# A change to a kernel

A Trainium2 kernel in Tile. Each change is traced through the code before it is run; then its result is given, and at the end why.

## The inputs

From the reference program:

~~~python
kernel_name = 'mk_adj_preln_d2_adj_128_641b36'
def setup_inputs(seed: int = 0):
    np.random.seed(seed)
    _w = jnp.asarray
    def _rec_inputs():
        import jax
        import jax.numpy as jnp
        _gk = jax.random.key(seed)
        x = -0.003407 + 1.001 * jax.random.normal(jax.random.fold_in(_gk, 1), (3327, 128), jnp.float32)
        _a = jax.random.bernoulli(jax.random.fold_in(_gk, 2), 0.00961827, (3327, 3327))
        _a = jnp.logical_or(_a, jnp.swapaxes(_a, -1, -2))
        _a = jnp.logical_or(_a, jnp.eye(3327, dtype=bool))
        _af = _a.astype(jnp.float32)
        _af = _af * jax.random.uniform(jax.random.fold_in(_gk, 3), (3327, 3327), jnp.float32, 0.05, 1)
        adj = _af
        return x, adj
    x, adj = _rec_inputs()
    def _L0_gnn_setup():
        import jax, jax.numpy as jnp
        import numpy as np
        N = 1024
        IN_DIM = 128
        OUT_DIM = 128
        HEADS = 4
        def _gatv2_head(x, A_shape, w1, w2, a, Wlin):
            x1 = x @ w1
            x2 = x @ w2
            E = jax.nn.leaky_relu(x1[:, None, :] + x2[None, :, :], negative_slope=0.01)
            s = E @ a
            s = jnp.tanh(s / 8.0) * 8.0
            s = jnp.exp(s) * A_shape
            s = s / jnp.sum(s, axis=-1, keepdims=True)
            out = s @ x @ Wlin.T
            return jax.nn.leaky_relu(out, negative_slope=0.01)
        key = jax.random.key(seed)
        ks = jax.random.split(key, 7)
        x = jax.random.normal(ks[0], (N, IN_DIM), dtype=jnp.float32)
        A_shape = jax.random.uniform(ks[1], (N, N), dtype=jnp.float32)
        w1 = jax.random.normal(ks[2], (HEADS, IN_DIM, OUT_DIM), dtype=jnp.float32)
        w2 = jax.random.normal(ks[3], (HEADS, IN_DIM, OUT_DIM), dtype=jnp.float32)
        a = jax.random.normal(ks[4], (HEADS, OUT_DIM), dtype=jnp.float32)
        Wlin = jax.random.normal(ks[5], (HEADS, OUT_DIM, IN_DIM), dtype=jnp.float32) * (1.0 / np.sqrt(IN_DIM))
        w = jax.random.normal(ks[6], (OUT_DIM * HEADS, OUT_DIM), dtype=jnp.float32)
        return {'x': x, 'A_shape': A_shape, 'w1': w1, 'w2': w2, 'a': a, 'Wlin': Wlin, 'w': w}
    _L0_gnn_all = _L0_gnn_setup()
    _L0_gnn_in = {k: v for k, v in _L0_gnn_all.items() if k in ('w1', 'w2', 'a', 'Wlin', 'w', )}
    del _L0_gnn_all
    def _L1_gnn_setup():
        import jax, jax.numpy as jnp
        import numpy as np
        N = 8192
        IN_DIM = 128
        OUT_DIM = 128
        EDGE_P = 0.002
        key = jax.random.key(seed)
        k1, k2, k3, k4 = jax.random.split(key, 4)
        H = jax.random.normal(k1, (N, IN_DIM), dtype=jnp.float32)
        A = (jax.random.uniform(k2, (N, N)) < EDGE_P).astype(jnp.float32)
        limit = np.sqrt(6.0 / (IN_DIM + OUT_DIM)).astype(np.float32)
        W = jax.random.uniform(k3, (OUT_DIM, IN_DIM), minval=-limit, maxval=limit, dtype=jnp.float32)
        bound = 1.0 / np.sqrt(IN_DIM)
        b = jax.random.uniform(k4, (OUT_DIM,), minval=-bound, maxval=bound, dtype=jnp.float32)
        return {'H': H, 'A': A, 'W': W, 'b': b}
    _L1_gnn_all = _L1_gnn_setup()
    _L1_gnn_in = {k: v for k, v in _L1_gnn_all.items() if k in ('W', 'b', )}
    del _L1_gnn_all
    return {
        "x": x,
        "adj": adj,
        "L0_gnn_w1": _L0_gnn_in["w1"],
        "L0_gnn_w2": _L0_gnn_in["w2"],
        "L0_gnn_a": _L0_gnn_in["a"],
        "L0_gnn_Wlin": _L0_gnn_in["Wlin"],
        "L0_gnn_w": _L0_gnn_in["w"],
        "L1_gnn_W": _L1_gnn_in["W"],
        "L1_gnn_b": _L1_gnn_in["b"],
    }
~~~

## The kernel

This version passes the check below. Parts that the changes do not touch are left out, as marked.

~~~python
from contextlib import ExitStack
import concourse.bass as bass
import concourse.tile as tile
from concourse import mybir
from concourse.bass import ds
from concourse.masks import make_identity
from concourse._compat import with_exitstack
F32 = mybir.dt.float32
AF = mybir.ActivationFunctionType
OP = mybir.AluOpType
AX = mybir.AxisListType
PSUM = bass.MemoryType.PSUM
P = 128
SLOPE = 0.01
CAP = 8.0
EPS = 1e-5
BANK = 512
def _inv_sqrt(nc, pool, out, v):
    shape = list(v.shape)
    root = pool.tile(shape, F32, name="is_root")
    nc.scalar.activation(root, v, AF.Sqrt)
    r = pool.tile(shape, F32, name="is_r")
    nc.vector.reciprocal(r, root)
    q = pool.tile(shape, F32, name="is_q")
    nc.vector.tensor_mul(q, r, r)
    nc.vector.tensor_mul(q, q, v)
    nc.vector.tensor_scalar(q, q, -0.5, 1.5, op0=OP.mult, op1=OP.add)
    nc.vector.tensor_mul(out, r, q)
def _norm_relu(nc, pool, out, x):
    _, nb, d = x.shape
    big = [P, nb, d]
    tot = pool.tile([P, nb], F32, name="ln_tot")
    nc.vector.tensor_reduce(tot, x, AX.X, OP.add)
    mean = pool.tile([P, nb], F32, name="ln_mean")
    nc.vector.tensor_scalar(mean, tot, 1.0 / d, None, op0=OP.mult)
    nc.vector.tensor_sub(out, x, mean[:, :, None].to_broadcast(big))
    sq = pool.tile(big, F32, name="ln_sq")
    nc.scalar.activation(sq, out, AF.Square)
    sqs = pool.tile([P, nb], F32, name="ln_sqs")
    nc.vector.tensor_reduce(sqs, sq, AX.X, OP.add)
    var = pool.tile([P, nb], F32, name="ln_var")
    nc.vector.tensor_scalar(var, sqs, 1.0 / d, EPS, op0=OP.mult, op1=OP.add)
    rstd = pool.tile([P, nb], F32, name="ln_rstd")
    _inv_sqrt(nc, pool, rstd, var)
    nc.vector.scalar_tensor_tensor(out, out, 0.0, rstd[:, :, None].to_broadcast(big), op0=OP.max, op1=OP.mult)
SLOTS = 32
EXTRA = 40
HALF = 64
OVT = 3
ROW = 198
FEAT = 64
WORK = 133
def _dense_layer0(tc, nc, x, adj, w1, w2, a, wlin, w, x_sb, ident):
    NP, D = x.shape
    H = w1.shape[0]
    NB = NP // P
    BIG = [P, NB, D]
    parts, at = [], 0
# ... lines 59 to 62 left out
    x_v = x.rearrange("(b p) d -> p b d", p=P)
    for lo in range(0, NB, 13):
        hi = min(NB, lo + 13)
        nc.sync.dma_start(x_sb[:, lo:hi, :], x_v[:, lo:hi, :])
    with ExitStack() as l0:
        res = l0.enter_context(tc.tile_pool(name="d_res", bufs=1))
        h_sb = res.tile(BIG, F32, name="d_h")
        hT = res.tile([P, NP], F32, name="d_hT")
        x2T = res.tile([P, H, NP], F32, name="d_x2T")
        w1_sb = res.tile([P, H, D], F32, name="d_w1")
        wlinT = res.tile([P, H, D], F32, name="d_wlinT")
        w_sb = res.tile([P, H, D], F32, name="d_w")
        aT = res.tile([P, H], F32, name="d_aT")
        lin = res.tile([P, H, P], F32, name="d_lin")
        sel = res.tile([P, H, 63], F32, name="d_sel")
        nc.scalar.dma_start(w1_sb, w1.rearrange("h k d -> k h d"))
        nc.scalar.dma_start(w_sb, w.rearrange("(h k) d -> k h d", k=P))
        with tc.tile_pool(name="d_pre", bufs=1) as pre, tc.tile_pool(
            name="d_pre_ps", bufs=4, space=PSUM
        ) as pre_ps:
            w2_sb = pre.tile([P, H, D], F32, name="d_w2")
            nc.scalar.dma_start(w2_sb, w2.rearrange("h k d -> k h d"))
            wlin_sb = pre.tile([P, H, D], F32, name="d_wlin")
            nc.scalar.dma_start(wlin_sb, wlin.rearrange("h o d -> o h d"))
            a_sb = pre.tile([H, D], F32, name="d_a")
            nc.scalar.dma_start(a_sb, a)
            pt = pre_ps.tile([P, H, P], F32, name="d_pre_t")
# ... lines 90 to 92 left out
            pt = pre_ps.tile([P, H, P], F32, name="d_pre_t")
# ... lines 94 to 99 left out
            for b0 in range(0, NB, 4):
                n = min(4, NB - b0)
                pt = pre_ps.tile([P, 4, P], F32, name="d_pre_t")
# ... lines 103 to 105 left out
                for h in range(H):
                    px = pre_ps.tile([P, BANK], F32, name="d_pre_x")
                    nc.tensor.matmul(px[:, :n * P], w2_sb[:, h, :], hT[:, b0 * P:(b0 + n) * P], start=True, stop=True)
                    nc.scalar.copy(x2T[:, h, b0 * P:(b0 + n) * P], px[:, :n * P])
        blk = l0.enter_context(tc.tile_pool(name="d_blk", bufs=1))
        rpool = l0.enter_context(tc.tile_pool(name="d_rpool", bufs=4))
        spool = l0.enter_context(tc.tile_pool(name="d_spool", bufs=2))
        tpool = l0.enter_context(tc.tile_pool(name="d_tpool", bufs=2))
        ps_sc = l0.enter_context(tc.tile_pool(name="d_ps_sc", bufs=2, space=PSUM))
        ps_tr = l0.enter_context(tc.tile_pool(name="d_ps_tr", bufs=1, space=PSUM))
        ps_acc = l0.enter_context(tc.tile_pool(name="d_ps_acc", bufs=1, space=PSUM))
        x_flat = x_sb.rearrange("p b d -> p (b d)")
        with tc.For_i(0, NB, 1) as ib:
            adjb = blk.tile([P, NP], F32, name="d_adjb")
            nc.sync.dma_start(adjb, adj[ds(ib * P, P), :])
            hTb = blk.tile([P, P], F32, name="d_hTb")
            nc.vector.tensor_copy(hTb, hT[:, ds(ib * P, P)])
            pu = ps_tr.tile([P, H, P], F32, name="d_tr")
            for h in range(H):
                nc.tensor.matmul(pu[:, h, :], w1_sb[:, h, :], hTb, start=True, stop=True)
            x1T = blk.tile([P, H, P], F32, name="d_x1T")
            nc.vector.tensor_copy(x1T, pu)
            pp = ps_acc.tile([P, P], F32, name="d_acc")
            for h in range(H):
                nc.tensor.matmul(pp[:, h:h + 1], x1T[:, h, :], aT[:, h:h + 1], start=True, stop=True)
            bias = blk.tile([P, H], F32, name="d_bias")
            nc.vector.tensor_scalar(bias, pp[:, :H], SLOPE / CAP, None, op0=OP.mult)
            outT = blk.tile([P, H, P], F32, name="d_outT")
            for h in range(H):
                s = spool.tile([P, NP], F32, name="d_s")
                for c0, width in parts:
                    chunks = [(o, min(BANK, width - o)) for o in range(0, width, BANK)]
                    ps = ps_sc.tile([P, 3, BANK], F32, name="d_ps")
                    for c, (o, n) in enumerate(chunks):
                        nc.tensor.matmul(ps[:, c, :n], lin[:, h, :], x2T[:, h, c0 + o:c0 + o + n], start=True, stop=False)
                    for m in range(32):
                        rs = []
                        for g in range(4):
                            r = rpool.tile([P, 3 * BANK - 256], F32, name="d_r")
# ... lines 145 to 164 left out
                tot = tpool.tile([P, 1], F32, name="d_tot")
                nc.vector.scalar_tensor_tensor(s, s, 1.0, adjb, op0=OP.mult, op1=OP.mult, accum_out=tot)
                inv = tpool.tile([P, 1], F32, name="d_inv")
                nc.vector.reciprocal(inv, tot)
                pa = ps_acc.tile([P, P], F32, name="d_acc")
                for j0 in range(0, NB, 4):
                    n = min(4, NB - j0)
                    pt = ps_tr.tile([P, 4, P], F32, name="d_tr")
                    for k in range(n):
                        nc.tensor.transpose(pt[:, k, :], s[:, (j0 + k) * P:(j0 + k + 1) * P], ident)
                    sT = tpool.tile([P, 4, P], F32, name="d_sT")
# ... lines 176 to 178 left out
                aggT = tpool.tile([P, P], F32, name="d_aggT")
                nc.vector.tensor_copy(aggT, pa)
                po = ps_tr.tile([P, 4, P], F32, name="d_tr")
                nc.tensor.matmul(po[:, 0, :], aggT, wlinT[:, h, :], start=True, stop=True)
                o1 = tpool.tile([P, P], F32, name="d_o1")
                nc.vector.tensor_scalar(o1, po[:, 0, :], inv, None, op0=OP.mult)
                o2 = tpool.tile([P, P], F32, name="d_o2")
                nc.vector.scalar_tensor_tensor(o2, o1, SLOPE, o1, op0=OP.mult, op1=OP.max)
                pq = ps_tr.tile([P, 4, P], F32, name="d_tr")
                nc.tensor.transpose(pq[:, 0, :], o2, ident)
                nc.vector.tensor_copy(outT[:, h, :], pq[:, 0, :])
            py = ps_acc.tile([P, P], F32, name="d_acc")
            for h in range(H):
                nc.tensor.matmul(py, outT[:, h, :], w_sb[:, h, :], start=(h == 0), stop=(h == H - 1))
            nc.vector.tensor_add(x_flat[:, ds(ib * P, P)], x_flat[:, ds(ib * P, P)], py)
def _sparse_layer0(tc, nc, x, adj, w1, w2, a, wlin, w, x_sb, deg, flag, ident):
    NP, D = x.shape
    H = w1.shape[0]
    NB = NP // P
    BIG = [P, NB, D]
    SEG = NP // 64
    NT = 32
    NG = 9
    NTAB = 2
    with ExitStack() as l0:
        res = l0.enter_context(tc.tile_pool(name="res", bufs=1))
        dram = l0.enter_context(tc.tile_pool(name="dram", bufs=1, space=bass.MemoryType.DRAM))
        tables = [dram.tile([2 * (NP + 1), ROW], F32, name=f"table{k}") for k in range(NTAB)]
        hT_d = dram.tile([P, NP], F32, name="hT_d")
        w1_sb = res.tile([P, H, D], F32, name="w1_sb")
        w2_sb = res.tile([P, H, D], F32, name="w2_sb")
        wlinT = res.tile([P, H, D], F32, name="wlinT")
        w_sb = res.tile([P, H, D], F32, name="w_sb")
        sel = res.tile([P, H, 63], F32, name="sel")
        p_all = res.tile([P, NB, 2 * H], F32, name="p_all")
        code = res.tile([P, NP], mybir.dt.uint16, name="code")
        iota_e = res.tile([P, 2 * OVT * P], F32, name="iota_e")
        epos = res.tile([P, 2 * OVT], F32, name="epos")
        tmask = res.tile([P, 16], F32, name="tmask")
        modsel = res.tile([P, P], F32, name="modsel")
        qmask = res.tile([P, 8], F32, name="qmask")
        hoff = res.tile([P, 2], F32, name="hoff")
        ones = res.tile([P, P], F32, name="ones")
        lower = res.tile([P, P], F32, name="lower")
        rowid = res.tile([P, 1], F32, name="rowid")
# ... lines 224 to 241 left out
        pa = l0.enter_context(tc.tile_pool(name="pa", bufs=1))
        pb = l0.enter_context(tc.tile_pool(name="pb", bufs=2))
        pat = l0.enter_context(tc.tile_pool(name="pat", bufs=2))
        ph = l0.enter_context(tc.tile_pool(name="ph", bufs=2))
        pr = l0.enter_context(tc.tile_pool(name="pr", bufs=2))
        pv = l0.enter_context(tc.tile_pool(name="pv", bufs=1))
        ps_tr = l0.enter_context(tc.tile_pool(name="ps_tr", bufs=2, space=PSUM))
        ps_z = l0.enter_context(tc.tile_pool(name="ps_z", bufs=3, space=PSUM))
        ps_s = l0.enter_context(tc.tile_pool(name="ps_s", bufs=1, space=PSUM))
        ps_m = l0.enter_context(tc.tile_pool(name="ps_m", bufs=1, space=PSUM))
        ps_a = l0.enter_context(tc.tile_pool(name="ps_a", bufs=1, space=PSUM))
        class Blk:
            pass
        def load(b):
            blks[b].adjb = pa.tile([P, NP], F32, name="adjb")
            nc.sync.dma_start(blks[b].adjb, adj[b * P:(b + 1) * P, :])
        def prep(b, k):
            adjb = blks[b].adjb
            hTb = pb.tile([P, P], F32, name="hTb")
            nc.sync.dma_start(hTb, hT_d[:, b * P:(b + 1) * P])
            csum = pb.tile([P, 4], F32, name="csum")
            nc.scalar.activation(adjb, adjb, AF.Copy, accum_out=deg[:, b:b + 1])
            yield
            tab = tables[b % NTAB]
            k.tab = tab
            tab_v = [tab[t0:t0 + NP, :HALF].rearrange("(b p) c -> p b c", p=P) for t0 in (0, NP + 1)]
            def tables_step(j0):
                n = min(4, NB - j0)
                pt = ps_tr.tile([P, 4, P], F32, name="tr")
                for q in range(n):
                    nc.tensor.transpose(pt[:, q, :], adjb[:, (j0 + q) * P:(j0 + q + 1) * P], ident)
                at = pat.tile([P, 4, P], F32, name="at")
                nc.scalar.copy(at[:, :n, :], pt[:, :n, :])
                for hb in range(2):
                    nc.sync.dma_start(tab_v[hb][:, j0:j0 + n, :], at[:, :n, HALF * hb:HALF * hb + HALF])
            cand = pb.tile([P, 2, 256], F32, name="cand", bufs=1)
            tab_at = 0
            codes = None
            part = NP // 4
            for sgm in range(64):
                if sgm % 32 == 0:
                    codes = pa.tile([P, 2, part], mybir.dt.uint16, name="codes")
                    for i in range(2):
                        c0 = (sgm // 16 + i) * part
                        nc.vector.scalar_tensor_tensor(codes[:, i], adjb[:, c0:c0 + part], 0.0, code[:, c0:c0 + part],
                                                       op0=OP.not_equal, op1=OP.mult, accum_out=csum[:, sgm // 16 + i:sgm // 16 + i + 1])
                        yield
                nc.vector.max(cand[:, sgm // 32, 8 * (sgm % 32):8 * (sgm % 32) + 8],
                              codes.rearrange("p a b -> p (a b)")[:, sgm % 32 * SEG:(sgm % 32 + 1) * SEG])
                if sgm % 8 == 7:
                    yield
                if sgm % 8 == 3 and tab_at < NB:
                    tables_step(tab_at)
                    tab_at += 4
            while tab_at < NB:
                tables_step(tab_at)
                tab_at += 4
# ... lines 299 to 301 left out
            lists = pb.tile([P, 64 + 48], F32, name="lists")
            k.lists = lists
            for c in range(2):
                for r in range(SLOTS // 8):
                    top = lists[:, SLOTS * c + 8 * r:SLOTS * c + 8 * r + 8]
                    nc.vector.max(top, cand[:, c, :])
                    nc.vector.match_replace(out=cand[:, c, :], in_to_replace=top, in_values=cand[:, c, :], imm_value=0.0)
                    yield
            lq = pb.tile([P, 4, 8, 16], F32, name="lq", bufs=1)
            nc.vector.tensor_tensor(lq, modsel.rearrange("p (q s) -> p q s", q=8)[:, None].to_broadcast([P, 4, 8, 16]),
                                    lists[:, :64].rearrange("p (c s) -> p c s", c=4)[:, :, None, :].to_broadcast([P, 4, 8, 16]), OP.mult)
            yield
            yield
            pm = ps_m.tile([P, BANK], F32, name="pm")
            for c in range(4):
                nc.tensor.matmul(pm[:, 16 * c:16 * c + 16], lq[:, c].rearrange("p q s -> p (q s)"), tmask, start=True, stop=True)
            idx = pb.tile([P, 2, 4, 8], mybir.dt.int32, name="idx")
# ... lines 319 to 332 left out
            some = pb.tile([P, EXTRA], F32, name="some")
            cnt = pb.tile([P, 1], F32, name="cnt")
# ... lines 335 to 340 left out
            pm = ps_m.tile([P, BANK], F32, name="pm")
            nc.tensor.matmul(pm[:, :1], lower, cnt, start=True, stop=True)
            nc.vector.tensor_add(ext[:, 40:41], pm[:, :1], hoff[:, :1])
            end = pb.tile([P, 1], F32, name="end")
            nc.vector.tensor_add(end, cnt, ext[:, 40:41])
            yield
            lsum = pb.tile([P, 1], F32, name="lsum")
            nc.vector.tensor_reduce(lsum, lists[:, :64 + EXTRA], AX.X, OP.add)
            miss = pb.tile([P, 1], F32, name="miss")
# ... lines 350 to 355 left out
            oi = pb.tile([P, 2 * OVT * P], F32, name="oi")
# ... lines 357 to 362 left out
            pm = ps_m.tile([P, BANK], F32, name="pm")
# ... lines 364 to 366 left out
            ex = pb.tile([P, 2 * OVT, 48], F32, name="ex")
            nc.scalar.copy(ex, ex_ps)
            yield
            rel = pb.tile([P, 2 * OVT], F32, name="rel")
            nc.vector.tensor_sub(rel, epos, ex[:, :, 40])
            big = [P, 2 * OVT, EXTRA]
            hit = pb.tile(big, F32, name="lq", bufs=1)
# ... lines 374 to 376 left out
            hits = pb.tile([P, 2 * OVT], F32, name="hits")
            nc.vector.tensor_reduce(hits, hit, AX.X, OP.add)
            idxo = pb.tile([P, 2, OVT], mybir.dt.int32, name="idxo")
# ... lines 380 to 385 left out
            pm = ps_m.tile([P, BANK], F32, name="pm")
            nc.tensor.matmul(pm, hTb, w1_sb.rearrange("p h d -> p (h d)"), start=True, stop=True)
            x1b = pb.tile([P, H * D], F32, name="x1b")
            nc.scalar.copy(x1b, pm)
            yield
            pm = ps_m.tile([P, BANK], F32, name="pm")
            for h in range(H):
                nc.tensor.matmul(pm[:, h * P:(h + 1) * P], w1_sb[:, h, :], hTb, start=True, stop=True)
            x1n = pb.tile([P, H, P], F32, name="x1n")
            nc.scalar.activation(x1n, pm[:, :H * P].rearrange("p (h i) -> p h i", h=H), AF.Copy, scale=-1.0)
            pmx = pb.tile([P, 16, H], F32, name="pmx")
# ... lines 397 to 400 left out
            pm = ps_m.tile([P, BANK], F32, name="pm")
            nc.tensor.matmul(pm[:, :16 * H], modsel, pmx.rearrange("p t h -> p (t h)"), start=True, stop=True)
            pex = pb.tile([P, 16, H], F32, name="pex")
# ... lines 404 to 406 left out
        def gather(k, hb):
            g = pg.tile([P, NT + OVT, ROW], F32, name="g")
            for t in range(NT + OVT):
                at = k.idx[:, hb, t // 8, t % 8:t % 8 + 1] if t < NT else k.idxo[:, hb, t - NT:t - NT + 1]
                nc.gpsimd.indirect_dma_start(
                    out=g[:, t, :], out_offset=None, in_=k.tab[:, :],
                    in_offset=bass.IndirectOffsetOnAxis(ap=at, axis=0))
            k.g[hb] = g
        def stage_t(k, hb, m):
            nk = 4 if m < 8 else OVT
            g = k.g[hb]
            pt = ps_tr.tile([P, 4, P], F32, name="tr")
            for q in range(nk):
                nc.tensor.transpose(pt[:, q, :], g[:, m * 4 + q, FEAT:FEAT + D], ident)
            hte = ph.tile([P, 4, P], F32, name="hte")
            nc.scalar.copy(hte[:, :nk, :], pt[:, :nk, :])
            return hte
        def stage_z(k, hb, m, hte, slot):
# ... lines 425 to 427 left out
            for h in range(H):
                z = ps_z.tile([P, BANK], F32, name="z")
                r = pr.tile([P, BANK], F32, name=f"r{h}")
# ... lines 431 to 442 left out
        def stage_r(k, hb, m, rs):
            n = 4 * P if m < 8 else OVT * P
            if m == 0:
                k.s = ps_s.tile([P, BANK], F32, name="s")
            for h in range(H):
                nc.tensor.matmul(k.s[32 * h:32 * h + 32, :n], sel[:, h, 31 - m:63 - m], rs[h][:, :n],
                                 start=(m == 0), stop=(m == 8))
        def finish(b, k, hb):
            g = k.g[hb]
            ssb = ph.tile([P, BANK], F32, name="ssb", bufs=1)
# ... lines 453 to 455 left out
            pt = ps_tr.tile([P, 4, P], F32, name="tr")
            for q in range(4):
                nc.tensor.transpose(pt[:, q, :], ssb[:, q * P:(q + 1) * P], ident)
            sc = pb.tile([P, NT + OVT, H], F32, name="sc")
# ... lines 460 to 468 left out
            th = pb.tile([P, NT + OVT, H], F32, name="th")
            nc.scalar.activation(th, sc, AF.Tanh, scale=1.0 / CAP)
            pe = pb.tile([P, NT + OVT, H], F32, name="pe")
            nc.scalar.activation(pe, th, AF.Exp, scale=CAP)
            yield
            wq = pb.tile([P, NT, 8], F32, name="wq", bufs=1)
# ... lines 475 to 478 left out
            wt = pv.tile([P, NT, H, 8], F32, name="wt", bufs=2)
# ... lines 480 to 483 left out
            am = pb.tile([P, OVT, HALF], F32, name="am", bufs=1)
            wo = pv.tile([P, OVT, 8, H, 8], F32, name="wo")
# ... lines 486 to 491 left out
            ag = ps_a.tile([P, 2, 256], F32, name="ag")
# ... lines 493 to 503 left out
            rec = pv.tile([P, 2], F32, name="rec")
            nc.vector.reciprocal(rec, ag[:, :, WORK - 1])
            agn = pv.tile([P, 2, D], F32, name="agn")
# ... lines 507 to 509 left out
            pt = ps_tr.tile([P, 4, P], F32, name="tr")
            for u in range(2):
                nc.tensor.transpose(pt[:, u, :], agn[:, u, :], ident)
            if hb == 0:
                k.agT = pv.tile([P, 16, H, 8], F32, name="agT")
# ... lines 515 to 519 left out
            po = ps_tr.tile([P, 4, P], F32, name="tr")
            for h in range(H):
                nc.tensor.matmul(po[:, h, :].rearrange("p (t q) -> p t q", q=8), wlinT[:, h, :], k.agT[:, :, h, :],
                                 start=True, stop=True)
            outT = pv.tile([P, H, P], F32, name="outT")
            nc.scalar.copy(outT, po)
            yield
            nc.vector.scalar_tensor_tensor(outT, outT, SLOPE, outT, op0=OP.mult, op1=OP.max)
            yield
            yield
            py = ps_tr.tile([P, 4, P], F32, name="tr")
            for h in range(H):
                nc.tensor.matmul(py[:, 0, :], outT[:, h, :], w_sb[:, h, :], start=(h == 0), stop=(h == H - 1))
            nc.vector.tensor_add(x_sb[:, b, :], x_sb[:, b, :], py[:, 0, :])
            yield
        blks = []
        for b in range(NB):
            k = Blk()
            k.g, k.ready = {}, False
            blks.append(k)
        NPREP = 58
        SLOTP = 6 * 2 * NG
        AHEAD = 0.5
        preps = [prep(b, blks[b]) for b in range(NB)]
        done = [0] * NB
        state = {"slot": 0, "fetched": 0, "limit": 3}
        ends = []
        def advance(upto):
            for b in range(NB):
                while done[b] < NPREP and b * NPREP + done[b] < upto:
                    if next(preps[b], "end") == "end":
                        done[b] = NPREP
                    else:
                        done[b] += 1
                        assert done[b] < NPREP
        def fetch():
            while state["fetched"] < min(state["limit"], 2 * NB) and blks[state["fetched"] // 2].ready:
                gather(blks[state["fetched"] // 2], state["fetched"] % 2)
                state["fetched"] += 1
        def allow():
            state["limit"] += 1
        def slot():
            state["slot"] += 1
            t = state["slot"] / SLOTP
            while ends and next(ends[0], "end") == "end":
                ends.pop(0)
            advance(NPREP * (1 + t + min(1.0, t) * AHEAD))
            fetch()
        groups = [(b, hb, m) for b in range(NB) for hb in range(2) for m in range(NG)]
        with tc.tile_pool(name="pre", bufs=1) as pre:
            load(0)
            rq3 = pre.tile([P, 8, 16], F32, name="rq3")
            nc.gpsimd.affine_select(rq3, ones[:, :1].to_broadcast([P, 8, 16]), [[-1, 8], [-8, 16]], OP.is_equal, 0.0,
                                    base=0, channel_multiplier=1)
            rq = pre.tile([P, 8], F32, name="rq")
            nc.vector.tensor_reduce(rq, rq3, AX.X, OP.add)
            nc.vector.tensor_copy(modsel.rearrange("p (q s) -> p q s", q=8), rq[:, :, None].to_broadcast([P, 8, 16]))
            wlin_sb = pre.tile([P, H, D], F32, name="wlin_sb")
            nc.scalar.dma_start(wlin_sb, wlin.rearrange("h o d -> o h d"))
            a_sb = pre.tile([H, D], F32, name="a_sb")
            nc.scalar.dma_start(a_sb, a)
            a_bc = pre.tile([P, H, D], F32, name="a_bc")
            nc.scalar.dma_start(a_bc, a[None, :, :].to_broadcast([P, H, D]))
            aT = pre.tile([P, H], F32, name="aT")
            pt = ps_z.tile([P, BANK], F32, name="z").rearrange("p (h i) -> p h i", h=H)
            for h in range(H):
                nc.tensor.transpose(pt[:, h, :], wlin_sb[:, h, :], ident)
            nc.vector.tensor_copy(wlinT, pt)
            pt = ps_z.tile([P, BANK], F32, name="z").rearrange("p (h i) -> p h i", h=H)
            nc.tensor.transpose(pt[:, 1, :H], a_sb, ident[:H, :H])
            nc.vector.tensor_copy(aT, pt[:, 1, :H])
            nc.vector.memset(sel, 0.0)
            nc.vector.tensor_scalar(sel[:, :, 31], aT, 1.0 - SLOPE, None, op0=OP.mult)
            wa = pre.tile([P, 3 * H], F32, name="wa")
            prod = pre.tile([P, H, D], F32, name="prod")
            nc.vector.tensor_mul(prod, w2_sb, a_bc)
            nc.vector.tensor_reduce(wa[:, :H], prod, AX.X, OP.add)
            nc.vector.tensor_mul(prod, w1_sb, a_bc)
            nc.vector.tensor_reduce(wa[:, H:2 * H], prod, AX.X, OP.add)
            nc.vector.tensor_scalar(wa[:, 2 * H:], wa[:, H:2 * H], SLOPE, None, op0=OP.mult)
            nc.vector.tensor_scalar(wa[:, :H], wa[:, :H], SLOPE, None, op0=OP.mult)
            hq = pre.tile([P, NB, ROW - FEAT], F32, name="hq")
            nc.vector.memset(hq[:, :, P:], 1.0)
            cen = pre.tile(BIG, F32, name="cen")
            tot = pre.tile([P, NB], F32, name="tot")
# ... lines 605 to 607 left out
            sq = pre.tile(BIG, F32, name="sq")
            nc.scalar.activation(sq, cen, AF.Square)
            var = pre.tile([P, NB], F32, name="var")
            nc.vector.tensor_reduce(var, sq, AX.X, OP.add)
            nc.vector.tensor_scalar(var, var, 1.0 / D, EPS, op0=OP.mult, op1=OP.add)
            rstd = pre.tile([P, NB], F32, name="rstd")
            _inv_sqrt(nc, pre, rstd, var)
            hT = pre.tile([P, NP], F32, name="hT")
            zero = pre.tile([1, ROW], F32, name="zero")
# ... lines 617 to 620 left out
            for b0 in range(0, NB, 4):
# ... lines 622 to 625 left out
                pt = ps_z.tile([P, BANK], F32, name="z").rearrange("p (h i) -> p h i", h=4)
# ... lines 627 to 629 left out
                px = ps_z.tile([P, BANK], F32, name="z")[:, :12 * H].rearrange("p (k c) -> p k c", k=4)
# ... lines 631 to 641 left out
        pg = l0.enter_context(tc.tile_pool(name="pg", bufs=3))
        with tc.manual_schedule():
# ... lines 644 to 646 left out
            for i in range(-1, n + 1):
# ... lines 648 to 651 left out
                if 0 <= i < n:
                    b, hb, m = groups[i]
                    rs[i] = stage_z(blks[b], hb, m, ht.pop(i), slot)
                if 0 <= i - 1 < n:
                    b, hb, m = groups[i - 1]
                    stage_r(blks[b], hb, m, rs.pop(i - 1))
                    if m == NG - 1:
                        ends.append(finish(b, blks[b], hb))
                    slot()
            while ends:
                slot()
@with_exitstack
def kernel_body(
    ctx: ExitStack,
    tc: tile.TileContext,
    x: bass.AP,
    adj: bass.AP,
    w1: bass.AP,
    w2: bass.AP,
    a: bass.AP,
    wlin: bass.AP,
    w: bass.AP,
    gw: bass.AP,
    gb: bass.AP,
    out: bass.AP,
):
    nc = tc.nc
    NP, D = x.shape
    NB = NP // P
    BIG = [P, NB, D]
    const = ctx.enter_context(tc.tile_pool(name="const", bufs=1))
    ident = const.tile([P, P], F32, name="ident")
    make_identity(nc, ident)
    x_sb = const.tile(BIG, F32, name="x_sb")
    x_v = x.rearrange("(b p) d -> p b d", p=P)
    for lo in range(0, NB, 13):
        hi = min(NB, lo + 13)
        nc.sync.dma_start(x_sb[:, lo:hi, :], x_v[:, lo:hi, :])
    deg = const.tile([P, NB], F32, name="deg")
    flag = const.tile([P, 1], F32, name="flag")
    gwT = const.tile([P, D], F32, name="gwT")
    gb_sb = const.tile([P, D], F32, name="gb_sb")
    nc.scalar.dma_start(gb_sb, gb[None, :].to_broadcast([P, D]))
    _sparse_layer0(tc, nc, x, adj, w1, w2, a, wlin, w, x_sb, deg, flag, ident)
    with tc.tile_pool(name="chk", bufs=1) as chk, tc.tile_pool(name="chk_ps", bufs=1, space=PSUM) as chk_ps:
        gw_sb = chk.tile([P, D], F32, name="gw_sb")
        nc.scalar.dma_start(gw_sb, gw)
        pt = chk_ps.tile([P, P], F32, name="chk_t")
        nc.tensor.transpose(pt, gw_sb, ident)
        nc.vector.tensor_copy(gwT, pt)
        nc.vector.tensor_scalar(deg, deg, 1.0, None, op0=OP.add)
        one = chk.tile([P, 1], F32, name="one")
        nc.vector.memset(one, 1.0)
        pf = chk_ps.tile([1, 1], F32, name="chk_f")
        nc.tensor.matmul(pf, flag, one, start=True, stop=True)
        missed = chk.tile([1, 1], mybir.dt.int32, name="missed")
        nc.vector.tensor_copy(missed, pf)
        rv = nc.values_load(missed[0:1, 0:1], min_val=0, max_val=2 * NP)
    with tc.If(rv > 0):
        _dense_layer0(tc, nc, x, adj, w1, w2, a, wlin, w, x_sb, ident)
    with ExitStack() as l1:
        res = l1.enter_context(tc.tile_pool(name="res1", bufs=1))
        apool = l1.enter_context(tc.tile_pool(name="apool", bufs=3))
        tpool = l1.enter_context(tc.tile_pool(name="tpool1", bufs=4))
        ps_t = l1.enter_context(tc.tile_pool(name="ps_t", bufs=4, space=PSUM))
        ps_o = l1.enter_context(tc.tile_pool(name="ps_o", bufs=2, space=PSUM))
        pos = res.tile([P, NB], F32, name="pos")
        nc.vector.tensor_scalar(pos, deg, 0.0, None, op0=OP.is_gt)
        safe = res.tile([P, NB], F32, name="safe")
        nc.vector.tensor_scalar(safe, pos, -1.0, 1.0, op0=OP.mult, op1=OP.add)
        lifted = res.tile([P, NB], F32, name="lifted")
        nc.vector.tensor_scalar(lifted, deg, 0.0, None, op0=OP.max)
        nc.vector.tensor_add(safe, safe, lifted)
        dinv = res.tile([P, NB], F32, name="dinv")
        _inv_sqrt(nc, res, dinv, safe)
        nc.vector.tensor_mul(dinv, dinv, pos)
        h1 = res.tile(BIG, F32, name="h1")
        _norm_relu(nc, res, h1, x_sb)
        hw = res.tile(BIG, F32, name="hw")
        for b0 in range(0, NB, 4):
            n = min(4, NB - b0)
            pt = ps_t.tile([P, 4, P], F32, name="pt")
            for k in range(n):
                nc.tensor.transpose(pt[:, k, :], h1[:, b0 + k, :], ident)
            h1T = tpool.tile([P, 4, P], F32, name="tT")
            nc.scalar.copy(h1T[:, :n, :], pt[:, :n, :])
            for k in range(n):
                po = ps_o.tile([P, D], F32, name="po")
# ... lines 740 to 742 left out
        for ib in range(NB):
            adjb = apool.tile([P, NP], F32, name="adj1")
            nc.sync.dma_start(adjb, adj[ib * P:(ib + 1) * P, :])
            po = ps_o.tile([P, D], F32, name="po")
            for j0 in range(0, NB, 4):
                n = min(4, NB - j0)
                pt = ps_t.tile([P, 4, P], F32, name="pt")
                for k in range(n):
                    nc.tensor.transpose(pt[:, k, :], adjb[:, (j0 + k) * P:(j0 + k + 1) * P], ident)
                aT1 = tpool.tile([P, 4, P], F32, name="tT")
                if (j0 // 4) % 2:
                    nc.scalar.copy(aT1[:, :n, :], pt[:, :n, :])
                else:
                    nc.vector.tensor_copy(aT1[:, :n, :], pt[:, :n, :])
                for k in range(n):
                    nc.tensor.matmul(po, aT1[:, k, :], hw[:, j0 + k, :], start=(j0 + k == 0), stop=(j0 + k == NB - 1))
            t = tpool.tile([P, D], F32, name="t")
            nc.vector.tensor_add(t, po, hw[:, ib, :])
            t2 = tpool.tile([P, D], F32, name="t2")
            nc.scalar.activation(t2, t, AF.Relu, scale=dinv[:, ib:ib + 1])
            y = tpool.tile([P, D], F32, name="y")
            nc.vector.tensor_add(y, t2, x_sb[:, ib, :])
            nc.scalar.dma_start(out[ib * P:(ib + 1) * P, :], y)
_N, _D = 3327, 128
_NPAD = 3328
def kernel(x, adj, L0_gnn_w1, L0_gnn_w2, L0_gnn_a, L0_gnn_Wlin, L0_gnn_w, L1_gnn_W, L1_gnn_b):
    import numpy as _np
    import concourse.bacc as _bacc
    import concourse.tile as _tile
    from concourse.bass_utils import run_bass_kernel_spmd as _run
    xp = _np.zeros((_NPAD, _D), _np.float32)
    xp[:_N] = _np.asarray(x)
    ap = _np.zeros((_NPAD, _NPAD), _np.float32)
    ap[:_N, :_N] = _np.asarray(adj)
    for i in range(_N, _NPAD):
        ap[i, i] = 1.0
    given = {
        "x": xp, "adj": ap, "w1": L0_gnn_w1, "w2": L0_gnn_w2, "a": L0_gnn_a, "Wlin": L0_gnn_Wlin,
        "w": L0_gnn_w, "W": L1_gnn_W, "b": L1_gnn_b,
    }
    nc = _bacc.Bacc("TRN2", target_bir_lowering=False, num_devices=1)
    arrays, args = {}, []
    for name, v in given.items():
        v = _np.ascontiguousarray(v)
        arrays[f"in_{name}_dram"] = v
        args.append(nc.dram_tensor(f"in_{name}_dram", v.shape, mybir.dt.from_np(v.dtype), kind="ExternalInput").ap())
    args.append(nc.dram_tensor("out_0_dram", (_NPAD, _D), F32, kind="ExternalOutput").ap())
    with _tile.TileContext(nc) as tc:
        kernel_body(tc, *args)
    r = _run(nc, [arrays], core_ids=[0])
    return r.results[0]["out_0_dram"][:_N]
~~~

## The check

Each version is built for the chip and then run in the instruction-level simulator with its race detector on. The run must end, and the outputs must be finite and agree with the reference within bounds. A version can fail by a data race, a semaphore race, a deadlock, NaN or inf, wrong values, a read of memory that it has not written, or a refusal by the build. The simulator fills memory that was never written with NaN and refuses most reads of bytes that still belong to an earlier tile. Tile gives a tile its slot at its first write; tiles of one tag take their slots in the order in which the code first writes them, while other ready work may be reordered; a deadlock over slots is found when the kernel is built.

## Change 1, to the kernel above

~~~diff
--- before.py
+++ after.py
@@ -191,7 +191,7 @@
             for h in range(H):
                 nc.tensor.matmul(py, outT[:, h, :], w_sb[:, h, :], start=(h == 0), stop=(h == H - 1))
             nc.vector.tensor_add(x_flat[:, ds(ib * P, P)], x_flat[:, ds(ib * P, P)], py)
-def _sparse_layer0(tc, nc, x, adj, w1, w2, a, wlin, w, x_sb, deg, flag, ident):
+def _sparse_layers(tc, nc, x, adj, w1, w2, a, wlin, w, gw, gb_sb, gwT, x_sb, dinv, flag, ident, out):
     NP, D = x.shape
     H = w1.shape[0]
     NB = NP // P
@@ -205,6 +205,9 @@
         dram = l0.enter_context(tc.tile_pool(name="dram", bufs=1, space=bass.MemoryType.DRAM))
         tables = [dram.tile([2 * (NP + 1), ROW], F32, name=f"table{k}") for k in range(NTAB)]
         hT_d = dram.tile([P, NP], F32, name="hT_d")
+        xn_d = dram.tile([NP, D], F32, name="xn_d")
+        NS = -(-NB // 4)
+        AT_d = dram.tile([NS * NP, 4 * P], F32, name="AT_d")
         w1_sb = res.tile([P, H, D], F32, name="w1_sb")
         w2_sb = res.tile([P, H, D], F32, name="w2_sb")
         wlinT = res.tile([P, H, D], F32, name="wlinT")
@@ -252,6 +255,16 @@
         ps_a = l0.enter_context(tc.tile_pool(name="ps_a", bufs=1, space=PSUM))
         class Blk:
             pass
+        def inv_root(y, v):
+            n = v.shape[1]
+            yi, vi = y.bitcast(mybir.dt.int32), v.bitcast(mybir.dt.int32)
+            nc.vector.tensor_scalar(yi, vi, 1, None, op0=OP.arith_shift_right)
+            nc.vector.tensor_scalar(yi, yi, -1.0, float(0x5F3759DF), op0=OP.mult, op1=OP.add)
+            q = pb.tile([P, n], F32, name="q")
+            for _ in range(3):
+                nc.vector.tensor_mul(q, y, y)
+                nc.vector.scalar_tensor_tensor(q, q, -0.5, v, op0=OP.mult, op1=OP.mult)
+                nc.vector.scalar_tensor_tensor(y, q, 1.5, y, op0=OP.add, op1=OP.mult)
         def load(b):
             blks[b].adjb = pa.tile([P, NP], F32, name="adjb")
             nc.sync.dma_start(blks[b].adjb, adj[b * P:(b + 1) * P, :])
@@ -260,7 +273,8 @@
             hTb = pb.tile([P, P], F32, name="hTb")
             nc.sync.dma_start(hTb, hT_d[:, b * P:(b + 1) * P])
             csum = pb.tile([P, 4], F32, name="csum")
-            nc.scalar.activation(adjb, adjb, AF.Copy, accum_out=deg[:, b:b + 1])
+            deg = pb.tile([P, 1], F32, name="deg")
+            nc.scalar.activation(adjb, adjb, AF.Copy, accum_out=deg)
             yield
             tab = tables[b % NTAB]
             k.tab = tab
@@ -274,6 +288,9 @@
                 nc.scalar.copy(at[:, :n, :], pt[:, :n, :])
                 for hb in range(2):
                     nc.sync.dma_start(tab_v[hb][:, j0:j0 + n, :], at[:, :n, HALF * hb:HALF * hb + HALF])
+                at0 = (b // 4) * NP
+                nc.sync.dma_start(AT_d[at0 + j0 * P:at0 + (j0 + n) * P, b % 4 * P:b % 4 * P + P].rearrange("(b p) c -> p b c", p=P),
+                                  at[:, :n, :])
             cand = pb.tile([P, 2, 256], F32, name="cand", bufs=1)
             tab_at = 0
             codes = None
@@ -299,6 +316,13 @@
                 yield
             if b + 1 < NB:
                 load(b + 1)
+            dv = pb.tile([P, 3], F32, name="dv")
+            nc.vector.tensor_scalar(dv[:, :1], deg, 1.0, None, op0=OP.add)
+            nc.vector.tensor_scalar(dv[:, 1:2], dv[:, :1], 0.0, None, op0=OP.is_gt)
+            nc.vector.tensor_scalar(dv[:, 2:], dv[:, 1:2], -1.0, 1.0, op0=OP.mult, op1=OP.add)
+            nc.vector.scalar_tensor_tensor(dv[:, :1], dv[:, :1], 0.0, dv[:, 2:], op0=OP.max, op1=OP.add)
+            k.dv = dv
+            yield
             lists = pb.tile([P, 64 + 48], F32, name="lists")
             k.lists = lists
             for c in range(2):
@@ -530,14 +554,41 @@
             py = ps_tr.tile([P, 4, P], F32, name="tr")
             for h in range(H):
                 nc.tensor.matmul(py[:, 0, :], outT[:, h, :], w_sb[:, h, :], start=(h == 0), stop=(h == H - 1))
-            nc.vector.tensor_add(x_sb[:, b, :], x_sb[:, b, :], py[:, 0, :])
+            xn = pv.tile([P, D], F32, name="xn")
+            st = pb.tile([P, 3], F32, name="st")
+            nc.vector.scalar_tensor_tensor(xn, x_sb[:, b, :], 1.0, py[:, 0, :], op0=OP.mult, op1=OP.add, accum_out=st[:, :1])
+            nc.sync.dma_start(xn_d[b * P:(b + 1) * P, :], xn)
+            yield
+            nc.vector.tensor_scalar(st[:, :1], st[:, :1], -1.0 / D, None, op0=OP.mult)
+            cen = pv.tile([P, D], F32, name="cen1")
+            nc.vector.tensor_scalar(cen, xn, st[:, :1], None, op0=OP.add)
+            sq = pv.tile([P, D], F32, name="sq1")
+            nc.vector.scalar_tensor_tensor(sq, cen, 1.0, cen, op0=OP.mult, op1=OP.mult, accum_out=st[:, 1:2])
+            nc.vector.tensor_scalar(st[:, 1:2], st[:, 1:2], 1.0 / D, EPS, op0=OP.mult, op1=OP.add)
+            nc.vector.tensor_copy(st[:, 2:], k.dv[:, :1])
+            yield
+            rs = pb.tile([P, 2], F32, name="rs")
+            inv_root(rs, st[:, 1:])
+            nc.vector.tensor_scalar(cen, cen, 0.0, rs[:, :1], op0=OP.max, op1=OP.mult)
+            nc.vector.tensor_mul(dinv[:, b:b + 1], rs[:, 1:], k.dv[:, 1:2])
+            yield
+            yield
+            pt = ps_tr.tile([P, 4, P], F32, name="tr")
+            nc.tensor.transpose(pt[:, 0, :], cen, ident)
+            nc.scalar.copy(sq, pt[:, 0, :])
+            yield
+            yield
+            ph1 = ps_tr.tile([P, 4, P], F32, name="tr")
+            nc.tensor.matmul(ph1[:, 0, :], sq, gwT, start=True, stop=True)
+            nc.vector.tensor_add(cen, ph1[:, 0, :], gb_sb)
+            nc.vector.tensor_scalar(x_sb[:, b, :], cen, dinv[:, b:b + 1], None, op0=OP.mult)
             yield
         blks = []
         for b in range(NB):
             k = Blk()
             k.g, k.ready = {}, False
             blks.append(k)
-        NPREP = 58
+        NPREP = 59
         SLOTP = 6 * 2 * NG
         AHEAD = 0.5
         preps = [prep(b, blks[b]) for b in range(NB)]
@@ -556,6 +607,9 @@
             while state["fetched"] < min(state["limit"], 2 * NB) and blks[state["fetched"] // 2].ready:
                 gather(blks[state["fetched"] // 2], state["fetched"] % 2)
                 state["fetched"] += 1
+            while 2 * NB <= state["fetched"] < min(state["limit"], 2 * NB + len(pieces)):
+                strip(*pieces[state["fetched"] - 2 * NB])
+                state["fetched"] += 1
         def allow():
             state["limit"] += 1
         def slot():
@@ -565,6 +619,54 @@
                 ends.pop(0)
             advance(NPREP * (1 + t + min(1.0, t) * AHEAD))
             fetch()
+        PIECE = 13
+        pieces = [(s, j0, min(PIECE, NB - j0)) for s in range(NS) for j0 in range(0, NB, PIECE)]
+        strips = {}
+        def strip(s, j0, n):
+            g = pg.tile([P, NT + OVT, ROW], F32, name="g")
+            v = g.rearrange("p t c -> p (t c)")[:, :n * 4 * P].rearrange("p (j i) -> p j i", j=n)
+            w = min(4, NB - 4 * s) * P
+            for k, lo in enumerate(range(0, n, 4)):
+                hi = min(n, lo + 4)
+                eng = nc.scalar if k % 2 else nc.sync
+                eng.dma_start(v[:, lo:hi, :w], AT_d[s * NP + (j0 + lo) * P:s * NP + (j0 + hi) * P, :w].rearrange("(j p) i -> p j i", p=P))
+            strips[s, j0] = v
+        def strip_out(s, po):
+            n = min(4, NB - 4 * s)
+            ot = ph.tile([P, 4, P], F32, name="hte")
+            nc.scalar.copy(ot[:, :n, :], po[:, :n * P].rearrange("p (b i) -> p b i", b=n))
+            xo = pr.tile([P, BANK], F32, name="r0").rearrange("p (b d) -> p b d", b=4)[:, :n]
+            rows = slice(4 * s * P, (4 * s + n) * P)
+            nc.sync.dma_start(xo, xn_d[rows, :].rearrange("(b p) d -> p b d", p=P))
+            yield
+            yield
+            pt = ps_tr.tile([P, 4, P], F32, name="tr")
+            for k in range(n):
+                nc.tensor.transpose(pt[:, k, :], ot[:, k, :], ident)
+            t = pr.tile([P, BANK], F32, name="r1").rearrange("p (b d) -> p b d", b=4)[:, :n]
+            nc.vector.tensor_add(t, pt[:, :n, :], x_sb[:, 4 * s:4 * s + n, :])
+            nc.vector.tensor_tensor(t, t, dinv[:, 4 * s:4 * s + n, None].to_broadcast([P, n, D]), OP.mult)
+            nc.vector.scalar_tensor_tensor(xo, t, 0.0, xo, op0=OP.max, op1=OP.add)
+            nc.scalar.dma_start(out[rows, :].rearrange("(b p) d -> p b d", p=P), xo)
+        def layer1():
+            ending = []
+            for s in range(NS):
+                w = min(4, NB - 4 * s) * P
+                po = ps_z.tile([P, BANK], F32, name="z")
+                for j in range(NB):
+                    if j == NB - 1 and s == 0:
+                        yield "all"
+                    nc.tensor.matmul(po[:, :w], x_sb[:, j, :], strips[s, j - j % PIECE][:, j % PIECE, :w],
+                                     start=(j == 0), stop=(j == NB - 1))
+                    if j % PIECE == PIECE - 1 or j == NB - 1:
+                        allow()
+                    while ending and next(ending[0], "end") == "end":
+                        ending.pop(0)
+                    yield "one"
+                ending.append(strip_out(s, po))
+            for e in ending:
+                for _ in e:
+                    pass
         groups = [(b, hb, m) for b in range(NB) for hb in range(2) for m in range(NG)]
         with tc.tile_pool(name="pre", bufs=1) as pre:
             load(0)
@@ -578,6 +680,8 @@
             nc.scalar.dma_start(wlin_sb, wlin.rearrange("h o d -> o h d"))
             a_sb = pre.tile([H, D], F32, name="a_sb")
             nc.scalar.dma_start(a_sb, a)
+            gw_sb = pre.tile([P, D], F32, name="gw_sb")
+            nc.scalar.dma_start(gw_sb, gw)
             a_bc = pre.tile([P, H, D], F32, name="a_bc")
             nc.scalar.dma_start(a_bc, a[None, :, :].to_broadcast([P, H, D]))
             aT = pre.tile([P, H], F32, name="aT")
@@ -586,7 +690,9 @@
                 nc.tensor.transpose(pt[:, h, :], wlin_sb[:, h, :], ident)
             nc.vector.tensor_copy(wlinT, pt)
             pt = ps_z.tile([P, BANK], F32, name="z").rearrange("p (h i) -> p h i", h=H)
+            nc.tensor.transpose(pt[:, 0, :], gw_sb, ident)
             nc.tensor.transpose(pt[:, 1, :H], a_sb, ident[:H, :H])
+            nc.vector.tensor_copy(gwT, pt[:, 0, :])
             nc.vector.tensor_copy(aT, pt[:, 1, :H])
             nc.vector.memset(sel, 0.0)
             nc.vector.tensor_scalar(sel[:, :, 31], aT, 1.0 - SLOPE, None, op0=OP.mult)
@@ -658,73 +764,25 @@
                     if m == NG - 1:
                         ends.append(finish(b, blks[b], hb))
                     slot()
+            lay = layer1()
+            todo = "one"
             while ends:
                 slot()
-@with_exitstack
-def kernel_body(
-    ctx: ExitStack,
-    tc: tile.TileContext,
-    x: bass.AP,
-    adj: bass.AP,
-    w1: bass.AP,
-    w2: bass.AP,
-    a: bass.AP,
-    wlin: bass.AP,
-    w: bass.AP,
-    gw: bass.AP,
-    gb: bass.AP,
-    out: bass.AP,
-):
-    nc = tc.nc
-    NP, D = x.shape
+                if todo == "one":
+                    todo = next(lay)
+            for _ in lay:
+                fetch()
+def _dense_layer1(tc, nc, adj, gb_sb, gwT, x_sb, dinv, ident, out):
+    NP = adj.shape[0]
     NB = NP // P
+    D = gwT.shape[1]
     BIG = [P, NB, D]
-    const = ctx.enter_context(tc.tile_pool(name="const", bufs=1))
-    ident = const.tile([P, P], F32, name="ident")
-    make_identity(nc, ident)
-    x_sb = const.tile(BIG, F32, name="x_sb")
-    x_v = x.rearrange("(b p) d -> p b d", p=P)
-    for lo in range(0, NB, 13):
-        hi = min(NB, lo + 13)
-        nc.sync.dma_start(x_sb[:, lo:hi, :], x_v[:, lo:hi, :])
-    deg = const.tile([P, NB], F32, name="deg")
-    flag = const.tile([P, 1], F32, name="flag")
-    gwT = const.tile([P, D], F32, name="gwT")
-    gb_sb = const.tile([P, D], F32, name="gb_sb")
-    nc.scalar.dma_start(gb_sb, gb[None, :].to_broadcast([P, D]))
-    _sparse_layer0(tc, nc, x, adj, w1, w2, a, wlin, w, x_sb, deg, flag, ident)
-    with tc.tile_pool(name="chk", bufs=1) as chk, tc.tile_pool(name="chk_ps", bufs=1, space=PSUM) as chk_ps:
-        gw_sb = chk.tile([P, D], F32, name="gw_sb")
-        nc.scalar.dma_start(gw_sb, gw)
-        pt = chk_ps.tile([P, P], F32, name="chk_t")
-        nc.tensor.transpose(pt, gw_sb, ident)
-        nc.vector.tensor_copy(gwT, pt)
-        nc.vector.tensor_scalar(deg, deg, 1.0, None, op0=OP.add)
-        one = chk.tile([P, 1], F32, name="one")
-        nc.vector.memset(one, 1.0)
-        pf = chk_ps.tile([1, 1], F32, name="chk_f")
-        nc.tensor.matmul(pf, flag, one, start=True, stop=True)
-        missed = chk.tile([1, 1], mybir.dt.int32, name="missed")
-        nc.vector.tensor_copy(missed, pf)
-        rv = nc.values_load(missed[0:1, 0:1], min_val=0, max_val=2 * NP)
-    with tc.If(rv > 0):
-        _dense_layer0(tc, nc, x, adj, w1, w2, a, wlin, w, x_sb, ident)
     with ExitStack() as l1:
         res = l1.enter_context(tc.tile_pool(name="res1", bufs=1))
         apool = l1.enter_context(tc.tile_pool(name="apool", bufs=3))
         tpool = l1.enter_context(tc.tile_pool(name="tpool1", bufs=4))
         ps_t = l1.enter_context(tc.tile_pool(name="ps_t", bufs=4, space=PSUM))
         ps_o = l1.enter_context(tc.tile_pool(name="ps_o", bufs=2, space=PSUM))
-        pos = res.tile([P, NB], F32, name="pos")
-        nc.vector.tensor_scalar(pos, deg, 0.0, None, op0=OP.is_gt)
-        safe = res.tile([P, NB], F32, name="safe")
-        nc.vector.tensor_scalar(safe, pos, -1.0, 1.0, op0=OP.mult, op1=OP.add)
-        lifted = res.tile([P, NB], F32, name="lifted")
-        nc.vector.tensor_scalar(lifted, deg, 0.0, None, op0=OP.max)
-        nc.vector.tensor_add(safe, safe, lifted)
-        dinv = res.tile([P, NB], F32, name="dinv")
-        _inv_sqrt(nc, res, dinv, safe)
-        nc.vector.tensor_mul(dinv, dinv, pos)
         h1 = res.tile(BIG, F32, name="h1")
         _norm_relu(nc, res, h1, x_sb)
         hw = res.tile(BIG, F32, name="hw")
@@ -763,6 +821,50 @@
             y = tpool.tile([P, D], F32, name="y")
             nc.vector.tensor_add(y, t2, x_sb[:, ib, :])
             nc.scalar.dma_start(out[ib * P:(ib + 1) * P, :], y)
+@with_exitstack
+def kernel_body(
+    ctx: ExitStack,
+    tc: tile.TileContext,
+    x: bass.AP,
+    adj: bass.AP,
+    w1: bass.AP,
+    w2: bass.AP,
+    a: bass.AP,
+    wlin: bass.AP,
+    w: bass.AP,
+    gw: bass.AP,
+    gb: bass.AP,
+    out: bass.AP,
+):
+    nc = tc.nc
+    NP, D = x.shape
+    NB = NP // P
+    BIG = [P, NB, D]
+    const = ctx.enter_context(tc.tile_pool(name="const", bufs=1))
+    ident = const.tile([P, P], F32, name="ident")
+    make_identity(nc, ident)
+    x_sb = const.tile(BIG, F32, name="x_sb")
+    x_v = x.rearrange("(b p) d -> p b d", p=P)
+    for lo in range(0, NB, 13):
+        hi = min(NB, lo + 13)
+        nc.sync.dma_start(x_sb[:, lo:hi, :], x_v[:, lo:hi, :])
+    dinv = const.tile([P, NB], F32, name="dinv")
+    flag = const.tile([P, 1], F32, name="flag")
+    gwT = const.tile([P, D], F32, name="gwT")
+    gb_sb = const.tile([P, D], F32, name="gb_sb")
+    nc.scalar.dma_start(gb_sb, gb[None, :].to_broadcast([P, D]))
+    _sparse_layers(tc, nc, x, adj, w1, w2, a, wlin, w, gw, gb_sb, gwT, x_sb, dinv, flag, ident, out)
+    with tc.tile_pool(name="chk", bufs=1) as chk, tc.tile_pool(name="chk_ps", bufs=1, space=PSUM) as chk_ps:
+        one = chk.tile([P, 1], F32, name="one")
+        nc.vector.memset(one, 1.0)
+        pf = chk_ps.tile([1, 1], F32, name="chk_f")
+        nc.tensor.matmul(pf, flag, one, start=True, stop=True)
+        missed = chk.tile([1, 1], mybir.dt.int32, name="missed")
+        nc.vector.tensor_copy(missed, pf)
+        rv = nc.values_load(missed[0:1, 0:1], min_val=0, max_val=2 * NP)
+    with tc.If(rv > 0):
+        _dense_layer0(tc, nc, x, adj, w1, w2, a, wlin, w, x_sb, ident)
+        _dense_layer1(tc, nc, adj, gb_sb, gwT, x_sb, dinv, ident, out)
 _N, _D = 3327, 128
 _NPAD = 3328
 def kernel(x, adj, L0_gnn_w1, L0_gnn_w2, L0_gnn_a, L0_gnn_Wlin, L0_gnn_w, L1_gnn_W, L1_gnn_b):
~~~

### Trace

1. Hunks in order.
   - `_sparse_layer0` becomes `_sparse_layers` and gains `gw, gb_sb, gwT, dinv, out`.
   - DRAM tiles `xn_d` and `AT_d` are new.
   - `inv_root` is new, with `q` in `pb`.
   - `deg` becomes a `pb` tile `[P, 1]`.
   - `tables_step` gains a store to `AT_d`.
   - `prep` gains `dv` in `pb` (bufs=2), kept as `k.dv`, and one yield.
   - `finish` gains `xn`, `cen1`, `sq1` (pv), `st`, `rs` (pb) and two `tr` PSUM tiles. It writes `dinv` and overwrites `x_sb[:, b, :]`.
   - `NPREP` goes from 58 to 59.
   - `fetch` also issues `strip`; `strip`, `strip_out` and `layer1` are new, on tags `g`, `hte`, `r0`, `r1`, `z` and `tr`.
   - `gwT` is built in the `pre` pool.
   - The dense second layer moves under `tc.If`.

2. `AT_d`. NB = 26, NS = 7, NP = 3328. Block b writes rows `(b//4)*3328 + j0*128` onward and columns `b%4*128`. For b=0, j0=0 these are rows 0..511, columns 0..127. For b=13, j0=12 the rows start at 9984+1536, columns 128..255. For b=25, j0=24, n=2 the rows are 19968+3072..+3327, columns 128..255. `strip` reads `:w`, and w = 256 for s=6, so only written columns are read. The last row is 23295 of 23296, in bounds.

3. Strip tiles. A `g` tile holds 35*198 = 6930 floats per partition and a piece needs 13*512 = 6656, so it fits. There are 14 pieces. The limit starts at 3. If each of the 52 halves allows once (those lines are left out), the limit before the last half's allowance is 54, so pieces 52 and 53 of the combined count, strip 0 complete, can be issued before `layer1` reads `strips[0, 13]`. In `layer1`, `allow()` follows the last matmul of a piece and `fetch()` comes before the matmuls of the next. No missing key turns up.

4. Does `layer1` read `x_sb[:, 25, :]` before `finish(25, 1)` writes it? At s=0, j=25 it yields `"all"`. `todo` is then no longer `"one"`, so the loop only calls `slot()` until `ends` is empty. That yield closes it. Blocks 0..24 were finished earlier.

5. `inv_root`. The arguments are `rs` `[P,2]` and `st[:, 1:]` `[P,2]`. After the shift, the values are near 0x1FC00000 and pass through fp32 arithmetic, which is exact only below 2^24; the rounding is some tens of units in a seed. Three Newton steps, `y*(1.5 - 0.5*v*y*y)`, repair it. v is positive: variance + 1e-5, and max(deg+1, 0) plus the complement of the mask. `st` column 0 is written by `accum_out`, column 1 likewise and column 2 by the copy, all before use. The values hold.

6. Result formula. `x_sb` becomes `(relu(cen)*rstd @ gw.T + gb)*dinv`. `strip_out` adds this row to the aggregate, multiplies by `dinv`, takes the max with 0 and adds `xn_d`. That matches the removed code. `tensor_add(cen, ph1, gb_sb)` has one PSUM input, which is legal. `gwT` is copied from slot 0 of a `z` tile that a transpose wrote.

7. Yield count. `prep` gains exactly one yield and `NPREP` gains one, so `assert done[b] < NPREP` behaves as before.

8. Lifetime of `dv`. It is written in `prep(b)` and kept in `k.dv`. Its last reads are `nc.vector.tensor_copy(st[:, 2:], k.dv[:, :1])` and `tensor_mul(..., k.dv[:, 1:2])`, deep in the tail of `finish(b, hb)` that overwrites `x_sb[:, b, :]`, which follows both halves. The pool is `pb`, bufs=2. Question: does `prep(b+2)` write its `dv` before that tail of `finish(b)` is issued?

9. Position of `dv` in `prep`. Yields before it: 1 after the copy, 4 after the `codes` steps, 8 at `sgm % 8 == 7`, so 13. Tables: `tables_step` runs at sgm 3, 11, ..., 51, seven times for 26 blocks, so the `while tab_at < NB` loop does nothing. `dv` is therefore written in the 14th step.

10. Clock of `advance`. `upto = 59*(1 + t + min(1,t)*0.5)` with t = slot/108. Step 14 of `prep(2)` runs once `upto` exceeds 118+13 = 131, so 1.5t > 1.220, t = 0.814, slot 88. For later blocks, t > 1, the condition is 1.5 + t > b+2+13/59, so t = b+0.72.

11. Clock of `finish`. `finish(0, 1)` is appended after `stage_r` of group (0, 1, 8), which is i = 18 in the loop. The slot calls inside `stage_z` are left out; `SLOTP = 6*2*NG` = 108 states six per group, two halves of nine groups. Then `finish(0, 1)` starts near slot 113, and its `dv` reads come many yields later. With clearly fewer slots per group the preps could not keep up over 26 blocks, so a block must take about 108 slots. The order is thus `dv(2)` near slot 88, `dv(0)` reads after slot 113.

12. Slots by hand. `dv(0)` takes slot 0 and `dv(1)` slot 1. `dv(2)` needs slot 0, whose release depends on the readers in `finish(0, 1)`. The write of `dv(2)` and both reads are VectorE instructions, and the code puts the write first. Could the scheduler defer that write? The section is under `with tc.manual_schedule():`, whose name and whose hand-laid interleaving indicate the traced order is kept. VectorE is a strict FIFO by the Trainium skill's TensorE page on queue depths, so a write waiting at its head blocks the reads behind it. That is a cycle.

13. Could older `k` tiles refute this? At the start of `finish(b, 1)`, `prep(b+2)` stands near step 32. `pex` and `x1n` are written near the end of `prep`, so they survive. `idx` is consumed by gathers, earlier than `finish`. `lists` is written right after `dv`, and whether `finish` reads `k.lists` is in left-out lines; the printed uses are all in `prep`. That leaves some doubt but no contradiction.

14. Other new pb tiles. `deg` is read in its own `prep`. `st` and `rs` are used within one `finish`, and `ends[0]` alone advances. None is held across two blocks.

15. Weighing. Values, bounds and first reads hold. The only fault is `dv`, with two slots and three live tiles from `prep(2)` on. It occurs on every schedule that keeps the traced order, and a slot deadlock would be found at build. The remaining doubt is what `manual_schedule` permits and the unseen `k.lists` readers. The forecast is a deadlock.

Verdict before the run: it deadlocks (chance of passing: 27 in 100).

### Result

The version deadlocked.

~~~text
DeadlockException: Deadlock detected!
Tile dv_1881 (needed by I-1882, InstTensorScalarPtr from kernel.py::320) is waiting for a slot of tag 'dv' (without tag= or offset=, a tile's tag is its name) of pool 'pb' (bufs=2); all of that tag's slots are held by dv_1019, dv_476.
Tile z_1918 (needed by I-1920, InstMatmult from kernel.py::461) is waiting for a slot of tag 'z' (without tag= or offset=, a tile's tag is its name) of pool 'ps_z' (bufs=3); all of that tag's slots are held by z_1886, z_1906, z_1912.
If the tiles on a line above must be live at the same time, raise bufs= for their tag or give some of them another tag.
  line 892, in kernel: with _tile.TileContext(nc) as tc:
~~~

## Trying a fix

Steps 8 to 12 found it: by order of writing, `dv_476` and `dv_1019` are `dv(0)` and `dv(1)`, and `dv_1881` is `dv(2)`, refused the two slots of `pb`. The `z` line is likely its consequence. The repair must supply a third `dv` slot.

~~~diff
--- before.py
+++ after.py
@@ -317,5 +317,5 @@
             if b + 1 < NB:
                 load(b + 1)
-            dv = pb.tile([P, 3], F32, name="dv")
+            dv = pb.tile([P, 3], F32, name="dv", bufs=3)
             nc.vector.tensor_scalar(dv[:, :1], deg, 1.0, None, op0=OP.add)
             nc.vector.tensor_scalar(dv[:, 1:2], dv[:, :1], 0.0, None, op0=OP.is_gt)
~~~

By the trace's clock `dv(3)` is written near t = 1.72, slot 186, while `finish(0, 1)` starts near slot 113. One finish per half, advanced one step per slot, should end within about 54 slots, so three slots suffice. The extra tile holds three floats per partition, a small space cost. What remains is a left-out yield count and a second fault in the new strip section, which no run has yet reached. Chance of passing: 83 in 100.

The patched version passed the check.

The run confirms that one more `dv` slot cures the fault for the check, and the strip section, now reached, passed too; the patched version was not run on a chip. The forecast's "should end within about 54 slots" guessed at the left-out yields and slot calls; the pass shows only that three slots suffice. Nothing of the change is undone: the cost is one small tile in `pb`. The try's "must supply a third `dv` slot" is too strict: a tile with a column per block, as `deg` was before the change, would also give each block its own bytes, though that was not run. Since the patch changes only `bufs` of `dv`, the pass also bears out that the `z` line was a consequence.

## Why change 1 failed

The rule that decides: a slot is taken at a tile's first write and freed only after its last use, so where an engine's laid order is kept, the write that reuses a slot may not stand ahead of the reads that free it on that engine. The stated check gives the slot at the first write and the deadlock at build; that the order is kept here is inferred from `manual_schedule`, and the deadlock agrees.

Before the change, `deg` was one `const` tile with a column per block, `deg[:, b:b + 1]`, read after the sparse section, so no later block reused its bytes.

On a chip. The build stops while the instructions are being ordered, so no program exists and nothing reaches a chip.

On a chip. The build stops while the instructions are being ordered, so no program exists and nothing reaches a chip.

The trace in hindsight. The forecast of a deadlock was right, with the right cause. Steps 8 to 12 decided it. Step 11 rested on six slots per group, since the slot calls in `stage_z` are left out. Step 12 judged from the name that `manual_schedule` keeps the traced order, and step 13 left readers of `k.lists` open. The deadlock supports the first two. The patched version, which changes only `bufs` of `dv`, shows that `lists` needs no further slot for the build.

To carry over. When a change keeps a pool tile on a per-block object for a later stage, work out in slots of the hand-laid schedule when block b+bufs first writes that tag and when block b last reads it.
